# A change to a kernel

A Trainium2 kernel in raw Bass. Each change is traced through the code before it is run; then its result is given, and at the end why.

## The inputs

The reference program's inputs, by name, type and shape:

~~~text
x: float32 [4, 1024, 512]
ctx_1024: float32 [4, 1024, 512]
L0_xattn_Wq: float32 [512, 512]
L0_xattn_Wk: float32 [512, 512]
L0_xattn_Wv: float32 [512, 512]
L0_xattn_bv: float32 [512]
L0_xattn_Wo: float32 [512, 512]
L0_xattn_bo: float32 [512]
L0_ffn_controller: float32 [512, 32, 4]
L0_ffn_f1: float32 [512, 32, 4, 32]
L0_ffn_bias: float32 [32, 4, 32]
L0_ffn_f2: float32 [32, 4, 32, 512]
~~~

## The kernel

This version passes the check below. Parts that the changes do not touch are left out, as marked.

~~~python
from contextlib import ExitStack
import concourse.bass as bass
from concourse import mybir
F32 = mybir.dt.float32
F32R = mybir.dt.float32r
BF16 = mybir.dt.bfloat16
ALU = mybir.AluOpType
ACT = mybir.ActivationFunctionType
AX = mybir.AxisListType
P = 128
B, S, D = 4, 1024, 512
H, HD = 16, 32
HG = 4
NG = H // HG
T = B * S
CH = 512
NCH = T // CH
KD = D // P
TT = CH // P
E, ES = 32, 4
NE = E * ES
F = 32
GT = E
# ... lines 24 to 27 left out
MASKED = -1e30
# ... lines 29 to 43 left out
def project(nc, a, m):
    with ExitStack() as ctx:
        def sb(name, shape, dt):
            return ctx.enter_context(nc.sbuf_tensor(name, shape, dt))
        def sem(name):
            return ctx.enter_context(nc.semaphore(name))
# ... lines 50 to 53 left out
        ident = sb("ident", [P, P], F32)
        x_in = sb("x_in", [P, TT, D], F32)
        xn = sb("xn", [P, TT, D], F32)
        c_in = sb("c_in", [P, KD, CH], F32)
        c_hi = sb("c_hi", [P, KD, CH], F32R)
        c_lo = sb("c_lo", [P, KD, CH], F32R)
        t_hi = sb("t_hi", [P, KD, CH], F32R)
        t_lo = sb("t_lo", [P, KD, CH], F32R)
        k_hi = sb("k_hi_s", [P, NG, CH], F32R)
        k_lo = sb("k_lo_s", [P, NG, CH], F32R)
        q_hi = sb("q_hi_s", [P, NG, CH], F32R)
        q_lo = sb("q_lo_s", [P, NG, CH], F32R)
# ... lines 66 to 75 left out
        bank = ctx.enter_context(nc.psum_tensor("p1_bank", [P, 8, 512], F32))
# ... lines 77 to 102 left out
        with nc.Block() as block:
            @block.sync
            def _(sp):
                sp.dma_start(x_in[:], xr[0]).then_inc(x_loaded, 16)
                sp.dma_start(ident[:], a.ident).then_inc(consts_in, 16)
                sp.dma_start(bv_row[:], a.bv.unsqueeze(0).broadcast_to([P, D])).then_inc(consts_in, 16)
# ... lines 109 to 129 left out
                with sp.Fori(0, NCH - 1) as c:
# ... lines 131 to 136 left out
            def _(act):
                def weight_hi(n):
                    i = W_ORDER[n]
                    act.wait_ge(w_in[i], 16)
                    act.copy(w_hi[:, i], w_raw[:, i]).then_inc(w_hi_done, 1)
# ... lines 142 to 144 left out
                def next_chunk_hi(c, first):
# ... lines 146 to 148 left out
                    act.copy(c_hi[:], c_in[:]).then_inc(c_hi_done, 1)
# ... lines 150 to 152 left out
                def body(c, first, last):
                    for k in range(KD):
                        act.wait_ge(filled, c * GPC + k + 1)
                        act.copy(t_hi[:, k], bank[:, k]).then_inc(hi_done, 1)
# ... lines 157 to 159 left out
                    for g in range(NG):
# ... lines 161 to 163 left out
                        act.copy(k_hi[:, g], bank[:, 4 + g]).then_inc(hi_done, 1)
# ... lines 165 to 167 left out
                    for g in range(NG):
# ... lines 169 to 171 left out
                        act.copy(q_hi[:, g], bank[:, 4 + g]).then_inc(hi_done, 1)
                body(0, True, False)
                with act.Fori(1, NCH - 1) as c:
# ... lines 175 to 177 left out
            def _(dve):
# ... lines 179 to 181 left out
                def ln_rstd(c, n):
                    dve.wait_ge(sd_ready, c + 1)
                    link(c, n, dve.reciprocal(r0[:], sd[:]))
                    link(c, n + 1, dve.tensor_tensor(r1[:], r0[:], r0[:], ALU.mult))
                    link(c, n + 2, dve.tensor_tensor(r2[:], r1[:], ve[:], ALU.mult))
                    link(c, n + 3, dve.tensor_scalar(r1[:], r2[:], -0.5, 1.5, ALU.mult, ALU.add))
# ... lines 188 to 196 left out
                def stats_all(c):
# ... lines 198 to 205 left out
                    link(c, 3, dve.tensor_scalar(ve[:], mv[:, :, 1], EPS, None, ALU.add))
# ... lines 207 to 217 left out
                def body(c, first, last):
# ... lines 219 to 229 left out
                                          ALU.subtract).then_inc(lo_done, 1)
                    if not last:
                        stats_all(c + 1)
                    for t in range(TT):
                        dve.wait_ge(filled, c * GPC + 8 + t + 1)
                        if not first and t == 0:
                            dve.wait_ge(v_stored, 16 * c)
                        dve.tensor_tensor(v_out[:, t], bank[:, t], bv_row[:], ALU.add).then_inc(lo_done, 1)
                        if not last and t == 0:
                            ln_rstd(c + 1, 4)
                        if not last:
                            ln_apply(c + 1, t, False)
                    if not last:
                        ctx_lo(c + 1, False)
                    for g in range(NG):
                        dve.wait_ge(hi_done, c * APC + 8 + g + 1)
                        dve.tensor_tensor(q_lo[:, g], bank[:, 4 + g], q_hi[:, g].bitcast(F32),
                                          ALU.subtract).then_inc(lo_done, 1)
                body(0, True, False)
                with dve.Fori(1, NCH - 1) as c:
                    body(c, False, False)
                body(NCH - 1, False, True)
            @block.tensor
            def _(pe):
                pe.wait_ge(consts_in, 32)
                def split_product(out, lhs, rhs):
                    for k in range(KD):
                        (lh, ll), (rh, rl) = lhs(k), rhs(k)
                        pe.matmul(out, lh, rh, start=(k == 0), stop=False)
                        pe.matmul(out, lh, rl, start=False, stop=False)
                        mm = pe.matmul(out, ll, rh, start=False, stop=(k == KD - 1))
                    mm.then_inc(filled, 1)
                def body(c, first):
                    pe.wait_ge(xn_ready, c * TT + TT)
                    for k in range(KD):
                        if not first:
                            pe.wait_ge(lo_done, (c - 1) * GPC + 8 + k + 1)
                        for t in range(TT):
                            mm = pe.transpose(bank[:, k, t * P:(t + 1) * P], xn[:, t, k * P:(k + 1) * P], ident[:])
                        mm.then_inc(filled, 1)
                    pe.wait_ge(c_lo_done, c + 1)
                    if first:
                        pe.wait_ge(w_lo_done, 1)
                    for g in range(NG):
                        if not first:
                            pe.wait_ge(lo_done, (c - 1) * GPC + 12 + g + 1)
                        split_product(bank[:, 4 + g],
                                      lambda k: [w[:, 1, k, g * P:(g + 1) * P] for w in (w_hi, w_lo)],
                                      lambda k: [c_hi[:, k], c_lo[:, k]])
                    if first:
                        pe.wait_ge(w_lo_done, 2)
                    for t in range(TT):
                        pe.wait_ge(lo_done, c * GPC + t + 1)
                        split_product(bank[:, t],
                                      lambda k: [x[:, k, t * P:(t + 1) * P] for x in (c_hi, c_lo)],
                                      lambda k: [w_hi[:, 2, k], w_lo[:, 2, k]])
                    if first:
                        pe.wait_ge(w_lo_done, 3)
                    for g in range(NG):
                        pe.wait_ge(lo_done, c * GPC + 4 + g + 1)
                        split_product(bank[:, 4 + g],
                                      lambda k: [w[:, 0, k, g * P:(g + 1) * P] for w in (w_hi, w_lo)],
                                      lambda k: [t_hi[:, k], t_lo[:, k]])
                body(0, True)
                with pe.Fori(1, NCH) as c:
                    body(c, False)
def attend(nc, a, m):
    NIT = B * NG
    ST = S // P
    SLOTS = 3
    R = 3 * HD
    STEPS = [(0, 0), (0, 3), (0, 1), (0, 2)] + [(1, j) for j in (4, 0, 5, 1, 6, 2, 7, 3)]
    NS = len(STEPS)
    WIDTH = [CH * (sh + 1) - max(CH * sh, P * j) for sh, j in STEPS]
    DIAG = [k for k, (sh, j) in enumerate(STEPS) if P * j >= CH * sh]
    CHUNKS = []
    for h in range(HG):
        for i in range(ST):
            if i >= 4:
                CHUNKS.append((h, i, 0, CH, False))
# ... lines 310 to 321 stand in the diff
        def sem(name):
            return ctx.enter_context(nc.semaphore(name))
        ks = [sb(f"k_stack{i}", [P, HG, S], F32R) for i in range(SLOTS)]
# ... lines 325 to 341 stand in the diff
        MX, OB, DB = 4, 6, 7
        const_in = sem("const_in")
        const_ready = sem("const_ready")
        row_ready = sem("row_ready")
        loaded = [sem(f"loaded{i}") for i in range(SLOTS)]
        scored = sem("scored")
        exp_done = sem("exp_done")
        masked = sem("masked")
        step_done = sem("step_done")
        mx_filled = sem("mx_filled")
        mx_read = sem("mx_read")
        mx_ready = sem("mx_ready")
        mx_turned = sem("mx_turned")
# ... lines 355 to 361 stand in the diff
            b, g = it // NG, it % NG
            for stack, parts in ((ks[slot], (m.k_hi, m.k_lo, m.k_hi)), (qs[slot], (m.q_hi, m.q_hi, m.q_lo))):
                for r, part in enumerate(parts):
                    src = part.rearrange("g (h p) (b s) -> b g p h s", p=HD, b=B)[b, g]
                    eng.dma_start(stack[r * HD:(r + 1) * HD].bitcast(F32), src).then_inc(loaded[slot], 16)
            src = m.v.rearrange("(b t p) (g n) -> b g p t n", b=B, p=P, g=NG)[b, g]
            eng.dma_start(vt[slot][:], src).then_inc(loaded[slot], 16)
# ... lines 369 to 375 stand in the diff
                def place_max(it, slot):
                    sp.wait_ge(m_row_ready, it)
                    sp.dma_start(qs[slot][R:R + 1].rearrange("p h s -> p (h s)").bitcast(F32),
                                 m_row[:].bitcast(F32)).then_inc(m_placed, 16)
                def store(it, half, n):
                    sp.wait_ge(divided, n)
                    sp.dma_start(m.o.rearrange("g p (b s) -> b g p s", b=B)[it // NG, it % NG][:, half * CH:(half + 1) * CH],
                                 o_n[:, half]).then_inc(o_stored[half], 16)
                def body(it, slot, first, last, more):
                    prev = held(sp, it - 1)
                    ahead = held(sp, it + 2)
                    steps, two_it = held(sp, it * NS), held(sp, it * 2)
                    this_half, place_at = held(sp, it * 2 - 1), held(sp, it + 2)
                    if more:
                        if not first:
                            sp.wait_ge(step_done, steps)
                        load(sp, ahead, (slot + 2) % SLOTS)
                    if not first:
                        store(prev, 0, this_half)
                        store(prev, 1, two_it)
                    if not last:
                        place_max(place_at, (slot + 1) % SLOTS)
                place_max(1, 0)
                body(0, 0, True, False, True)
                with sp.Fori(0, (NIT - 4) // SLOTS) as g:
                    for u in range(SLOTS):
                        body(g * SLOTS + (1 + u), (1 + u) % SLOTS, False, False, True)
                for it in range(NIT - 3, NIT):
                    body(it, it % SLOTS, False, it == NIT - 1, it + 2 < NIT)
                store(NIT - 1, 0, 2 * NIT - 1)
                store(NIT - 1, 1, 2 * NIT)
                for half in range(2):
# ... lines 408 to 417 stand in the diff
                    first_tile = STEPS[k][1] == 0
                    e0 = ident[:, 0:1]
                    for h in range(HG):
                        pool.wait_ge(exp_done, (it * NS + k) * HG + h + 1)
                        pool.tensor_tensor(pt[:, k % 2, h, 0:1], e0, e0, ALU.mult if first_tile else ALU.subtract)
                        part = pt[:, k % 2, h, 1:P]
# ... lines 424 to 430 stand in the diff
                def body(it, first, second):
                    for k in DIAG:
                        mask(it, k)
                        if k == 0 and not first:
                            divide(it - 1, 0, second)
                        if k == 8 and not first:
                            divide(it - 1, 1, second)
                body(0, True, False)
                body(1, False, True)
                with pool.Fori(2, NIT) as it:
                    body(it, False, False)
                divide(NIT - 1, 0, False)
                divide(NIT - 1, 1, False)
            @block.vector
# ... lines 445 to 483 stand in the diff
                    act.wait_ge(mx_turned, it + 1)
                    if not first:
                        act.wait_ge(m_placed, it * 16)
                    act.activation(m_row[:], bank[0:HG * ST, MX, 0:P], ACT.Copy, scale=-1.0).then_inc(m_row_ready, 1)
                def take(it, half, first):
                    act.wait_ge(step_done, it * NS + (4 if half == 0 else NS))
# ... lines 490 to 496 stand in the diff
                        for h in range(HG):
                            act.wait_ge(scored, (it * NS + k) * HG + h + 1)
                            if h == 0 and not (first and k < 2):
                                act.wait_ge(step_done, it * NS + k - 1)
                            act.activation(pt[:, k % 2, h, 0:w], bank[:, h, 0:w], ACT.Exp,
                                           scale=SCALE).then_inc(exp_done, 1)
                        if k == 0 and not first:
                            take(it - 1, 1, False) if not isinstance(it, int) or it > 1 else take(0, 1, True)
                        if k == 4:
                            take(it, 0, first)
                        if k == MAX_STEPS and not last:
                            negate(it + 1, False)
                negate(0, True)
                body(0, True, False)
                body(1, False, False)
                with act.Fori(2, NIT - 1) as it:
                    body(it, False, False)
                body(NIT - 1, False, True)
# ... lines 515 to 521 stand in the diff
                        pe.wait_ge(m_row_ready, it)
                    ring = 4 if first else 2
                    if not (first and n < ring):
# ... lines 525 to 536 stand in the diff
                def scores(it, k, slot, first, heads):
                    sh, j = STEPS[k]
                    s0 = max(CH * sh, P * j)
                    w = CH * (sh + 1) - s0
                    if k == 0 and heads[0] == 0:
                        pe.wait_ge(m_placed, it * 16 + 16)
                    for h in heads:
                        if not (first and k == 0):
                            pe.wait_ge(exp_done, (it * NS + k - 1) * HG + h + 1)
                        pe.matmul(bank[:, h, 0:w], ks[slot][0:R + 1, h, j * P:(j + 1) * P],
                                  qs[slot][0:R + 1, h, s0:s0 + w], start=True, stop=True).then_inc(scored, 1)
                def values(it, k, slot, first):
                    sh, j = STEPS[k]
                    s0 = max(CH * sh, P * j)
# ... lines 551 to 557 stand in the diff
                        else:
                            pe.wait_ge(exp_done, (it * NS + k) * HG + h + 1)
                        pe.matmul(bank[h * HD:(h + 1) * HD, OB, c0:c0 + w], vt[slot][:, j, h * HD:(h + 1) * HD],
                                  pt[:, k % 2, h, 0:w], start=(k in (0, 4)), stop=(k in (3, NS - 1)),
                                  tile_position=(0, h * HD), skip_group_check=True)
                def sums(k):
                    sh, j = STEPS[k]
                    c0 = max(0, P * j - CH * sh)
                    w = CH - c0
                    for h in range(HG):
                        mm = pe.matmul(bank[h * HD:(h + 1) * HD, DB, c0:c0 + w], ones[:],
                                       pt[:, k % 2, h, 0:w], start=(k in (0, 4)), stop=(k in (3, NS - 1)),
                                       tile_position=(0, h * HD), skip_group_check=True)
                    mm.then_inc(step_done, 1)
                def body(it, slot, first, last, load_count):
                    nslot = (slot + 1) % SLOTS
                    for k in range(NS):
                        due = []
                        if not last:
                            if k == 0:
                                pe.wait_ge(loaded[nslot], load_count)
                            if k < MAX_STEPS:
                                due = list(range(DUE[k], DUE[k + 1]))
                        def some(parts_left):
                            for _ in range(-(-len(due) // parts_left)):
                                chunk(it + 1, due.pop(0), nslot, False)
# ... lines 584 to 599 stand in the diff
                turn(0)
                pe.wait_ge(row_ready, SLOTS)
                scores(0, 0, 0, True, range(HG))
                body(0, 0, True, False, LOADS)
                with pe.Fori(0, (NIT - 4) // SLOTS) as g:
                    for u in range(SLOTS):
                        body(g * SLOTS + (1 + u), (1 + u) % SLOTS, False, False,
                             (g + (2 + u) // SLOTS + 1) * LOADS)
                for it in range(NIT - 3, NIT):
                    body(it, it % SLOTS, False, it == NIT - 1, ((it + 1) // SLOTS + 1) * LOADS)
def dispatch(nc, a, m, inner):
    NT = S // P
    GB = S // GT
    GQ = P // GT
    CHAIN = 7
    with ExitStack() as ctx:
        def sb(name, shape, dt):
            return ctx.enter_context(nc.sbuf_tensor(name, shape, dt))
        def sem(name):
            return ctx.enter_context(nc.semaphore(name))
        f1 = sb("f1_sb", [P, KD, NE * F], F32)
        disp = sb("disp_t", [P, KD, NE, GB], F32)
        wo_raw = disp[:, 0, 0:NE // 2].rearrange("p e g -> p (e g)").rearrange("p (k n) -> p k n", k=KD)
        wo_hi = sb("wo_hi", [P, KD, D], F32R)
        wo_lo = sb("wo_lo", [P, KD, D], F32R)
        ctl = sb("ctl", [P, KD, NE], F32)
        bo_row = sb("bo_row", [P, D], F32)
        bias = sb("bias_sb", [P, E4], F32)
        ident = sb("ident3", [P, P], F32)
        tie = sb("tie", [P, GT], F32)
        blocks = sb("blocks3", [P, GQ], F32)
        o_raw = sb("o_raw", [P, 2, KD, P], F32)
        o_hi = sb("o_hi", [P, 2, KD, P], F32R)
        o_lo = sb("o_lo", [P, 2, KD, P], F32R)
        xb = sb("xb", [P, 2, D], F32)
        x2 = sb("x2", [P, 2, D], F32)
        xn = sb("xn3", [P, D], F32)
        xn_hi = sb("xn_hi", [P, 2, D], F32R)
        xn_lo = sb("xn_lo", [P, 2, D], F32R)
        xn_t = sb("xn_t", [P, 2, KD, P], F32)
        stats = sb("stats3", [P, 6], F32)
        mv = sb("mv3", [P, 2], F32)
        ve = sb("ve3", [P, 1], F32)
        sd = sb("sd3", [P, 1], F32)
        r0 = sb("r03", [P, 1], F32)
        r1 = sb("r13", [P, 1], F32)
        rstd = sb("rstd3", [P, 1], F32)
        gate = sb("gate3", [P, 1], F32)
        logits = sb("logits", [P, P], F32)
        best = sb("best", [P, GQ], F32)
        pick_t = sb("pick_t", [P, 2, P], F32)
        pick = sb("pick", [P, 2, GQ, NE], F32R)
        bank = ctx.enter_context(nc.psum_tensor("p3_bank", [P, 8, 512], F32))
        A, TB, LB, DB, EB, FB = 0, 2, 3, 4, 5, (7, 4)
        const_in = sem("c3_in")
        f1_in = sem("f1_in")
        wo_split = sem("wo_split")
        o_loaded = [sem(f"o_loaded{i}") for i in range(2)]
        x_loaded = [sem(f"x3_loaded{i}") for i in range(2)]
        x2_stored = [sem(f"x2_stored{i}") for i in range(2)]
        pick_stored = [sem(f"pick_stored{i}") for i in range(2)]
        o_hi_done = sem("o_hi_done")
        o_lo_done = sem("o_lo_done")
        xb_done = sem("xb_done")
        attended = sem("attended")
        x2_done = sem("x2_done")
        chain = sem("chain3")
        sd_done = sem("sd3_done")
        xn_done = sem("xn3_done")
        xn_hi_done = sem("xn3_hi_done")
        xn_lo_done = sem("xn3_lo_done")
        turned = sem("turned")
        xn_t_done = sem("xn_t_done")
        routed = sem("routed")
        tie_done = sem("tie_done")
        best_done = sem("best_done")
        pick_t_done = sem("pick_t_done")
        pick_turned = sem("pick_turned")
        pick_done = sem("pick_done")
        gathered = sem("gathered")
# ... lines 680 to 687 left out
        with nc.Block() as block:
            @block.sync
            def _(sp):
                for dst, src in ((wo_raw, a.wo_t.rearrange("(k p) n -> p k n", p=P)),
                                 (ident[:], a.ident), (ctl[:], a.controller.rearrange("(k p) n -> p k n", p=P)),
                                 (bo_row[:], a.bo.unsqueeze(0).broadcast_to([P, D])),
                                 (tie[:], a.tie_row.unsqueeze(0).broadcast_to([P, GT])),
                                 (blocks[:], a.block_cols), (bias[:], a.bias_col)):
                    sp.dma_start(dst, src).then_inc(const_in, 16)
# ... lines 697 to 709 left out
                with sp.Fori(1, B) as b:
# ... lines 711 to 717 left out
            def _(pool):
                pool.wait_ge(const_in, 16 * 7)
# ... lines 720 to 723 left out
                def x_part(b, n):
                    pool.wait_ge(x_loaded[n % 2], (b * (NT // 2) + n // 2) * 16 + 16)
                    pool.tensor_tensor(xb[:, n % 2], xb[:, n % 2], bo_row[:], ALU.add).then_inc(xb_done, 1)
# ... lines 727 to 740 left out
                with pool.Fori(1, B - 1) as b:
# ... lines 742 to 744 left out
            def _(act):
                act.wait_ge(const_in, 16 * 7)
                act.copy(wo_hi[:], wo_raw).then_inc(wo_split, 1)
                def o_part(b, n, first):
# ... lines 749 to 751 left out
                    act.copy(o_hi[:, n % 2], o_raw[:, n % 2]).then_inc(o_hi_done, 1)
                def take(b, n, k):
# ... lines 754 to 756 left out
                    to = (n - 2) % NT
                    act.copy(disp[:, k, :, to * GQ:(to + 1) * GQ].rearrange("p e g -> p g e"),
                             bank[:, EB + k % 2].rearrange("p (g e) -> p g e", g=GQ)).then_inc(taken_a, 1)
                def slot(b, n, first, last):
# ... lines 761 to 764 left out
                    if middle:
# ... lines 766 to 768 left out
                        act.copy(xn_t[:, (n - 1) % 2], bank[:, TB]).then_inc(xn_t_done, 1)
# ... lines 770 to 778 left out
                    if head:
# ... lines 780 to 783 left out
                        act.copy(xn_hi[:, n % 2], xn[:]).then_inc(xn_hi_done, 1)
                o_part(0, 0, True)
                for n in range(NT):
                    slot(0, n, True, False)
                with act.Fori(1, B - 1) as b:
                    for n in range(NT):
                        slot(b, n, False, False)
                for n in range(NT):
                    slot(B - 1, n, False, True)
                for n in range(2):
                    slot(B, n, False, True)
# ... lines 795 to 798 left out
            def _(dve):
                dve.wait_ge(const_in, 16 * 7)
# ... lines 801 to 806 left out
                def choose(b, i, n, first):
# ... lines 808 to 810 left out
                    dve.tensor_tensor(logits[:].rearrange(grouped, g=GQ),
                                      bank[:, LB, 0:P].rearrange(grouped, g=GQ),
                                      tie[:].unsqueeze(1).broadcast_to([P, GQ, GT]),
                                      ALU.add).then_inc(tie_done, 1)
                    dve.wait_ge(tie_done, i - 1)
                    dve.tensor_reduce(best[:], logits[:].rearrange(grouped, g=GQ), AX.X,
# ... lines 817 to 821 left out
                    dve.tensor_tensor(pick_t[:, n % 2].rearrange(grouped, g=GQ),
                                      logits[:].rearrange(grouped, g=GQ),
                                      best[:].unsqueeze(2).broadcast_to([P, GQ, GT]),
# ... lines 825 to 828 left out
                    dve.tensor_tensor(pick[:, n % 2],
                                      bank[:, DB, 0:NE].unsqueeze(1).broadcast_to([P, GQ, NE]),
                                      blocks[:].unsqueeze(2).broadcast_to([P, GQ, NE]),
                                      ALU.mult).then_inc(pick_done, 1)
                def slot(b, n, first):
                    i = b * NT + n
                    head, _, tail = stages(b, n)
                    if tail:
                        choose(b, i, n, first)
                    if head:
# ... lines 839 to 842 left out
                        dve.tensor_tensor(x2[:, n % 2], bank[:, A + n % 2], xb[:, n % 2],
                                          ALU.add).then_inc(x2_done, 1)
# ... lines 845 to 848 left out
                        dve.tensor_scalar(ve[:], mv[:, 1:2], EPS, None, ALU.add).then_inc(chain, 1)
                    if tail:
                        dve.wait_ge(gathered, (i - 2) * KD + 2)
                        to = (n - 2) % NT
                        dve.tensor_copy(disp[:, 1, :, to * GQ:(to + 1) * GQ].rearrange("p e g -> p g e"),
                                        bank[:, EB + 1].rearrange("p (g e) -> p g e", g=GQ)).then_inc(taken_v, 1)
                    if head:
                        dve.wait_ge(sd_done, i + 1)
                        link(i, 4, dve.reciprocal(r0[:], sd[:]))
                        link(i, 5, dve.scalar_tensor_tensor(r1[:], r0[:], r0[:, 0:1], ve[:], ALU.mult, ALU.mult))
                        link(i, 6, dve.tensor_scalar(r1[:], r1[:], -0.5, 1.5, ALU.mult, ALU.add))
# ... lines 860 to 867 left out
                def layer_one(b):
                    for half in range(2):
                        es = slice(half * (E4 // 2), (half + 1) * (E4 // 2))
                        dve.wait_ge(hidden, b * 2 + half - 1)
                        to = inner[:, es, :].rearrange("p e (b g) -> p b e g", b=B)[:, b - 1]
                        dve.tensor_tensor(to, bank[:, FB[half]].rearrange("p (e g) -> p e g", g=GB),
                                          bias[:, es].unsqueeze(2).broadcast_to([P, E4 // 2, GB]),
                                          ALU.add).then_inc(biased, 1)
                        dve.wait_ge(biased, b * 2 + half - 1)
                        dve.tensor_scalar(to, to, 0.0, None, ALU.max).then_inc(relued, 1)
                for n in range(NT):
                    slot(0, n, True)
                with dve.Fori(1, B) as b:
                    for n in range(NT):
                        slot(b, n, False)
                for n in range(2):
                    slot(B, n, False)
            @block.tensor
            def _(pe):
                pe.wait_ge(wo_split, 2)
                def project_out(n, ks):
                    for k in ks:
# ... lines 890 to 892 left out
                        mm = pe.matmul(bank[:, A + n % 2], ol, wo_hi[:, k], start=False, stop=(k == KD - 1))
                    return mm
                def gather(i, n, first, ks):
                    for k in ks:
                        oldest = first and n == 2
                        if k == 0 and not oldest:
                            pe.wait_ge(taken_a, (i - 2) * 3 - 1)
                        if k == 1 and not oldest:
# ... lines 901 to 910 left out
                def slot(b, n, first):
# ... lines 912 to 918 left out
                    if tail:
# ... lines 920 to 924 left out
                        pe.transpose(bank[:, DB, 0:P], pick_t[:, n % 2], ident[:]).then_inc(pick_turned, 1)
                    if head:
                        project_out(n, range(KD // 2, KD)).then_inc(attended, 1)
                    if middle:
# ... lines 929 to 931 left out
                        for k in range(KD):
                            mm = pe.transpose(bank[:, TB, k * P:(k + 1) * P], xn[:, k * P:(k + 1) * P], ident[:])
                        mm.then_inc(turned, 1)
# ... lines 935 to 938 left out
                    if middle:
# ... lines 940 to 942 left out
                        for k in range(KD):
                            mm = pe.matmul(bank[:, LB, 0:P], ctl[:, k], xn_t[:, (n - 1) % 2, k],
                                           start=(k == 0), stop=(k == KD - 1))
                        mm.then_inc(routed, 1)
# ... lines 947 to 950 left out
                def layer_one(b):
# ... lines 952 to 954 left out
                    for half in range(2):
                        for e in range(E4 // 2):
                            for k in range(KD):
                                for q in range(4):
                                    es = q * E4 + half * (E4 // 2) + e
                                    mm = pe.matmul(bank[q * F:(q + 1) * F, FB[half], e * GB:(e + 1) * GB],
# ... lines 961 to 963 left out
                        mm.then_inc(hidden, 1)
                for n in range(NT):
                    slot(0, n, True)
                with pe.Fori(1, B) as b:
                    for n in range(NT):
                        slot(b, n, False)
                for n in range(2):
                    slot(B, n, False)
def expand(nc, a, m, inner):
    GB = S // GT
    NT = S // P
    GQ = P // GT
    RING = 4
# ... lines 977 to 980 left out
    with ExitStack() as ctx:
        def sb(name, shape, dt):
            return ctx.enter_context(nc.sbuf_tensor(name, shape, dt))
        def sem(name):
            return ctx.enter_context(nc.semaphore(name))
# ... lines 986 to 996 left out
        bank = ctx.enter_context(nc.psum_tensor("p4_bank", [P, 8, 512], F32))
# ... lines 998 to 1020 left out
        with nc.Block() as block:
            @block.sync
            def _(sp):
# ... lines 1024 to 1049 left out
                with sp.Fori(1, B) as b:
# ... lines 1051 to 1055 left out
            def _(pool):
                pool.wait_ge(c_in, 16)
                def prepare(b, j, first):
                    if j % 2 == 0:
# ... lines 1060 to 1063 left out
                        src = values[:, b, j:j + 2].unsqueeze(2).broadcast_to([P, 2, 4, GB])
                        pool.tensor_tensor(d_lo[:, j // 2 % 2], src,
                                           blocks[:].unsqueeze(1).unsqueeze(3).broadcast_to([P, 2, 4, GB]),
# ... lines 1067 to 1073 left out
                with pool.Fori(1, B) as b:
# ... lines 1075 to 1077 left out
            def _(act):
                def prepare(b, j, first):
                    if j == 0:
# ... lines 1081 to 1083 left out
                        act.copy(in_hi[:], values[:, b]).then_inc(in_hi_done, 1)
# ... lines 1085 to 1092 left out
                    act.copy(w_hi[:, j % RING], f2[:, j]).then_inc(w_hi_done, 1)
                def body(b, first, last):
                    for j in range(E4):
# ... lines 1096 to 1100 left out
                        if j % 2 == 0:
# ... lines 1102 to 1104 left out
                            act.copy(stage[:, j % STAGE], bank[:, j % RING]).then_inc(staged_a, 1)
# ... lines 1106 to 1108 left out
                with act.Fori(1, B - 1) as b:
# ... lines 1110 to 1112 left out
            def _(dve):
                dve.wait_ge(c_in, 16)
                def prepare(b, j, first):
                    if j % 2 == 0:
# ... lines 1117 to 1122 left out
                        src = in_hi[:, j:j + 2].bitcast(F32).unsqueeze(2).broadcast_to([P, 2, 4, GB])
                        dve.tensor_tensor(d_hi[:, j // 2 % 2], src,
                                          blocks[:].unsqueeze(1).unsqueeze(3).broadcast_to([P, 2, 4, GB]),
# ... lines 1126 to 1129 left out
                def add(b):
                    dve.wait_ge(x_in, b * NT * 16)
                    for n in range(NT):
                        dve.wait_ge(summed, (b - 1) * NT + n + 1)
                        dve.tensor_tensor(x2[:, n], bank[:, RING + n % RING], x2[:, n], ALU.add).then_inc(added, 1)
                def body(b, first, last):
                    for j in range(E4):
# ... lines 1137 to 1146 left out
                        if j == COMBINE and not first:
                            add(b)
# ... lines 1149 to 1151 left out
                with dve.Fori(1, B - 1) as b:
                    body(b, False, False)
                body(B - 1, False, True)
                add(B)
            @block.tensor
            def _(pe):
                def make(b, j, first):
# ... lines 1159 to 1166 left out
                    to, r = bank[:, j % RING], j % RING
                    dh, dl = (d[:, j // 2 % 2, j % 2].rearrange("p q g -> p (q g)") for d in (d_hi, d_lo))
                    pe.matmul(to, dh, w_hi[:, r], start=True, stop=False)
                    pe.matmul(to, dh, w_lo[:, r], start=False, stop=False)
                    pe.matmul(to, dl, w_hi[:, r], start=False, stop=True).then_inc(made, 1)
                def combine(b, oldest):
# ... lines 1173 to 1175 left out
                    for n in range(NT):
                        if not (oldest and n < RING):
                            pe.wait_ge(added, (b - 1) * NT + n - RING + 1)
                        for g in range(GQ):
                            mm = pe.matmul(bank[g * GT:(g + 1) * GT, RING + n % RING],
                                           pick[:, n, g * GT:(g + 1) * GT], y[:, n * GQ + g],
                                           start=True, stop=True, tile_position=(0, g * GT))
                        mm.then_inc(summed, 1)
# ... lines 1184 to 1190 left out
                with pe.Fori(2, B) as b:
                    body(b, False)
                combine(B, False)
def build(nc, a, m, phases=(1, 2, 3, 4)):
# ... lines 1195 to 1198 left out
    with nc.sbuf_tensor("inner", [P, E4, NGR], F32) as inner:
# ... lines 1200 to 1202 left out
def layout(**inputs):
# ... lines 1204 to 1209 left out
    ban = np.where(r[:, None] >= r[None, :], np.float32(MASKED), np.float32(0))
    ban0 = ban.copy()
    ban0[0, 0] = 0.0
    out = {
        "x": arr(i["x"]),
        "ctx_t": arr(ctx.reshape(NCH, CH, D).transpose(0, 2, 1)),
# ... lines 1216 to 1225 left out
        "ident": np.eye(P, dtype=np.float32),
        "mask_st": arr(np.stack([ban.T, ban0.T])),
# ... lines 1228 to 1244 left out
~~~

## The check

Each version is built for the chip and then run in the instruction-level simulator with its race detector on. The run must end, and the outputs must be finite and agree with the reference within bounds. A version can fail by a data race, a semaphore race, a deadlock, NaN or inf, wrong values, a read of memory that it has not written, or a refusal by the build. The simulator fills memory that was never written with NaN and refuses most reads of bytes that still belong to an earlier tile. The race detector takes semaphore waits and drains, with what follows from them, as order. Queue order serves between TensorE's matmuls and transposes, except in the row-tile case below; on another engine it does not order a compute instruction's write after an earlier compute instruction's read, whatever the distance. It also counts as data races, when nothing orders them, two engines on one PSUM bank and 32-partition quadrant, reads included; two matmuls from different row tiles of one tiling mode into one bank and quadrant; and two Pool instructions in which different Q7 cores both read or both write the same 16 partitions, the cores being counted from each operand's start partition. A wait on an engine's compute instruction covers its earlier compute instructions. Most reads of SBUF or PSUM bytes last written under another tensor's name are refused, padding included.

## Change 1, to the kernel above

~~~diff
--- before.py
+++ after.py
@@ -310,12 +310,11 @@
             t0 = CH * (i // 4)
             CHUNKS.append((h, i, t0, (i + 1) * P - t0, True))
     NC = len(CHUNKS)
+    TRIED = [sum(w for *_, w, diag in CHUNKS[:n] if diag) for n in range(NC)]
     MAX_STEPS = 9
     LOADS = 7 * 16
     DUE = [NC * sum(WIDTH[:k]) // sum(WIDTH[:MAX_STEPS]) for k in range(MAX_STEPS + 1)]
-    RP = 8
-    RW = CH // RP
-    AFTER = {6 + 3 * q: q for q in range(RP)}
+    NB = CH // 32
     with ExitStack() as ctx:
         def sb(name, shape, dt):
             return ctx.enter_context(nc.sbuf_tensor(name, shape, dt))
@@ -325,17 +324,18 @@
         qs = [sb(f"q_stack{i}", [P, HG, S], F32R) for i in range(SLOTS)]
         vt = [sb(f"v_tile{i}", [P, ST, P], F32) for i in range(SLOTS)]
         pt = sb("p_t", [P, 2, HG, CH], F32)
-        mask_f = sb("mask_f", [P, 2, P], F32)
-        mask_st = sb("mask_st", [P, 2, P], BF16)
+        ban = sb("ban", [P, CH], F32)
+        ban0 = sb("ban0", [P, P], F32)
+        tried = sb("tried", [P, sum(w for *_, w, diag in CHUNKS if diag)], BF16)
         ident = sb("ident2", [P, P], F32)
-        ident_b = sb("ident_b", [P, P], BF16)
         ones = sb("ones", [P, HD], F32)
         mx_a = sb("mx_a", [P, HG * ST], F32)
         mx_b = sb("mx_b", [P, HG * ST], F32)
         mx = sb("mx", [P, HG * ST], F32)
         m_row = sb("m_row", [HG * ST, P], F32R)
         o_sb = sb("o_sb", [P, 2, CH], F32)
-        d_sb = sb("d_sb", [P, 2, CH], F32)
+        d_t = sb("d_t", [P, 2, NB, 32], F32)
+        r_t = sb("r_t", [P, 2, NB], F32)
         r_sb = sb("r_sb", [P, 2, CH], F32)
         o_n = sb("o_n", [P, 2, CH], F32)
         bank = ctx.enter_context(nc.psum_tensor("p2_bank", [P, 8, 512], F32))
@@ -355,7 +355,9 @@
         m_row_ready = sem("m_row_ready")
         m_placed = sem("m_placed")
         o_read = sem("o_read")
+        d_read = sem("d_read")
         inverted = sem("inverted")
+        spread = sem("spread")
         divided = sem("divided")
         o_stored = [sem(f"o_stored{i}") for i in range(2)]
         def load(eng, it, slot):
@@ -369,7 +371,8 @@
         with nc.Block() as block:
             @block.sync
             def _(sp):
-                sp.dma_start(mask_f[:], a.mask_st.rearrange("v s t -> s v t")).then_inc(const_in, 16)
+                sp.dma_start(ban[:, CH - P:CH], a.mask_st[0]).then_inc(const_in, 16)
+                sp.dma_start(ban0[:], a.mask_st[1]).then_inc(const_in, 16)
                 sp.dma_start(ident[:], a.ident).then_inc(const_in, 16)
                 load(sp, 0, 0)
                 load(sp, 1, 1)
@@ -408,10 +411,7 @@
                     sp.wait_ge(o_stored[half], 16 * NIT)
             @block.gpsimd
             def _(pool):
-                pool.wait_ge(const_in, 32)
-                pool.tensor_copy(ident_b[:], ident[:]).then_inc(const_ready, 1)
-                pool.tensor_copy(mask_st[:], mask_f[:]).then_inc(const_ready, 1)
-                pool.wait_ge(const_ready, 4)
+                pool.wait_ge(const_in, 48)
                 for i in range(SLOTS):
                     pool.memset(ks[i][R:R + 1].bitcast(F32), 1.0).then_inc(row_ready, 1)
                 def mask(it, k):
@@ -424,7 +424,8 @@
                         pool.affine_select(part, part, [[1, P - 1]], ALU.is_ge, 0.0, base=0,
                                            channel_multiplier=-1).then_inc(masked, 1)
                 def divide(it, half, first):
-                    pool.wait_ge(inverted, (it * 2 + half) * RP + RP)
+                    pool.wait_ge(spread, it * 2 + half + 1)
+                    pool.wait_ge(o_read, it * 2 + half + 1)
                     if not first:
                         pool.wait_ge(o_stored[half], it * 16)
                     pool.tensor_tensor(o_n[:, half], o_sb[:, half], r_sb[:, half], ALU.mult).then_inc(divided, 1)
@@ -445,39 +446,48 @@
             def _(dve):
                 dve.memset(ones[:], 1.0).then_inc(const_ready, 1)
                 dve.memset(mx_b[:], -3e38).then_inc(const_ready, 1)
-                dve.wait_ge(const_ready, 4)
-                def invert(hf, half, q, first):
-                    if q == 0:
-                        dve.wait_ge(o_read, hf * 2 + 2)
-                        if not first:
-                            dve.wait_ge(divided, hf - 1)
-                    dve.reciprocal(r_sb[:, half, q * RW:(q + 1) * RW], d_sb[:, half, q * RW:(q + 1) * RW]
-                                   ).then_inc(inverted, 1)
-                def maxima(it, first, older, older_first):
+                dve.memset(ban[:, 0:CH - P], 0.0).then_inc(const_ready, 1)
+                dve.wait_ge(const_in, 48)
+                dve.wait_ge(const_ready, 3)
+                def invert(it, half, first):
+                    n = it * 2 + half
+                    dve.wait_ge(step_done, it * NS + (4 if half == 0 else NS))
+                    dve.transpose(d_t[:, half].rearrange("p b c -> p (b c)"), bank[:, DB]).then_inc(d_read, 1)
+                    dve.wait_ge(d_read, n + 1)
+                    dve.reciprocal(r_t[:, half], d_t[:, half, :, 0]).then_inc(inverted, 1)
+                    if not first:
+                        dve.wait_ge(divided, n - 1)
+                    dve.wait_ge(inverted, n + 1)
+                    dve.transpose(r_sb[:, half], r_t[:, half].unsqueeze(2).broadcast_to([P, NB, 32])
+                                  ).then_inc(spread, 1)
+                def maxima(it, first, older, older_first, oldest):
                     for n, (h, i, t0, w, diag) in enumerate(CHUNKS):
+                        if n == 0 and older:
+                            invert(it - 2, 1, oldest)
+                        if n == DUE[4] and not first:
+                            invert(it - 1, 0, older_first)
                         if n == 0 and not first:
                             dve.wait_ge(mx_ready, it)
                         dve.wait_ge(mx_filled, it * NC + n + 1)
-                        to = mx_a if t0 == 0 else mx_b
-                        dve.tensor_reduce(to[:, h * ST + i:h * ST + i + 1], bank[:, MX + n % (4 if first else 2), 0:w], AX.X,
-                                          ALU.max).then_inc(mx_read, 1)
-                        if n in AFTER and older:
-                            invert(it * 2 - 3, 1, AFTER[n], older_first)
+                        to = (mx_a if t0 == 0 else mx_b)[:, h * ST + i:h * ST + i + 1]
+                        got = bank[:, MX + n % (4 if first else 2), 0:w]
+                        if diag:
+                            dve.tensor_tensor_reduce(tried[:, TRIED[n]:TRIED[n] + w], got, ban0[:] if i == 0 else ban[:, CH - w:CH],
+                                                     1.0, -3e38, ALU.add, ALU.max, to).then_inc(mx_read, 1)
+                        else:
+                            dve.tensor_reduce(to, got, AX.X, ALU.max).then_inc(mx_read, 1)
                     dve.wait_ge(mx_read, it * NC + NC)
                     if not first:
                         dve.wait_ge(mx_turned, it)
                     dve.tensor_tensor(mx[:], mx_a[:], mx_b[:], ALU.max).then_inc(mx_ready, 1)
-                    if not first:
-                        for q in range(RP):
-                            invert(it * 2 - 2, 0, q, not older)
-                maxima(0, True, False, False)
-                maxima(1, False, False, False)
-                maxima(2, False, True, True)
-                with dve.Fori(3, NIT) as it:
-                    maxima(it, False, True, False)
-                for hf in range(2 * NIT - 3, 2 * NIT):
-                    for q in range(RP):
-                        invert(hf, hf % 2, q, False)
+                maxima(0, True, False, False, False)
+                maxima(1, False, False, True, False)
+                maxima(2, False, True, False, True)
+                for it in range(3, NIT):
+                    maxima(it, False, True, False, False)
+                invert(NIT - 2, 1, False)
+                invert(NIT - 1, 0, False)
+                invert(NIT - 1, 1, False)
             @block.scalar
             def _(act):
                 def negate(it, first):
@@ -490,7 +500,6 @@
                     if not first:
                         act.wait_ge(divided, it * 2 + half - 1)
                     act.copy(o_sb[:, half], bank[:, OB]).then_inc(o_read, 1)
-                    act.copy(d_sb[:, half], bank[:, DB]).then_inc(o_read, 1)
                 def body(it, first, last):
                     for k, (sh, j) in enumerate(STEPS):
                         w = CH * (sh + 1) - max(CH * sh, P * j)
@@ -515,7 +524,8 @@
                 take(NIT - 1, 1, False)
             @block.tensor
             def _(pe):
-                pe.wait_ge(const_ready, 4)
+                pe.wait_ge(const_in, 48)
+                pe.wait_ge(const_ready, 3)
                 def chunk(it, n, slot, first):
                     h, i, t0, w, diag = CHUNKS[n]
                     if n == 0 and not first:
@@ -525,12 +535,8 @@
                         pe.wait_ge(mx_read, it * NC + n - ring + 1)
                     to = MX + n % ring
                     out = bank[:, to, 0:w]
-                    mm = pe.matmul(out, qs[slot][0:R, h, i * P:(i + 1) * P], ks[slot][0:R, h, t0:t0 + w],
-                                   start=True, stop=not diag)
-                    if diag:
-                        mm = pe.matmul(bank[:, to, w - P:w], ident_b[:], mask_st[:, 1 if i == 0 else 0],
-                                       start=False, stop=True)
-                    mm.then_inc(mx_filled, 1)
+                    pe.matmul(out, qs[slot][0:R, h, i * P:(i + 1) * P], ks[slot][0:R, h, t0:t0 + w],
+                              start=True, stop=True).then_inc(mx_filled, 1)
                 def turn(it):
                     pe.wait_ge(mx_ready, it + 1)
                     pe.transpose(bank[0:HG * ST, MX, 0:P], mx[:], ident[:]).then_inc(mx_turned, 1)
@@ -551,7 +557,8 @@
                     w = CH * (sh + 1) - s0
                     c0 = s0 - CH * sh
                     if k in (0, 4) and not (first and k == 0):
-                        pe.wait_ge(o_read, (it * 2 + sh) * 2)
+                        pe.wait_ge(o_read, it * 2 + sh)
+                        pe.wait_ge(d_read, it * 2 + sh)
                     for h in range(HG):
                         if k in DIAG:
                             pe.wait_ge(masked, (it * len(DIAG) + DIAG.index(k)) * HG + h + 1)
@@ -584,16 +591,14 @@
                         nxt = (it, k + 1, slot) if k < NS - 1 else None if last else (it + 1, 0, nslot)
                         if nxt:
                             scores(*nxt, False, (0, 1))
-                        some(4)
+                        some(2)
                         if nxt:
                             scores(*nxt, False, (2, 3))
                         if k == MAX_STEPS and not last:
                             turn(it + 1)
-                        some(3)
+                        some(1)
                         values(it, k, slot, first)
-                        some(2)
                         sums(k)
-                        some(1)
                 pe.wait_ge(loaded[0], LOADS)
                 for n in range(NC):
                     chunk(0, n, 0, True)
~~~

### Trace

1. The hunks in order.
 - Constants: `TRIED` and `NB = 16` are added; `RP`, `RW`, `AFTER` go.
 - Buffers: `ban`, `ban0`, `tried`, `d_t`, `r_t` replace `mask_f`, `mask_st`, `ident_b`, `d_sb`.
 - Semaphores: `d_read` and `spread` are added.
 - sync: three constant DMAs instead of two.
 - gpsimd: two copies are removed; `divide` waits on `spread` and `o_read`.
 - vector: `invert` becomes transpose, reciprocal, transpose; `maxima` uses `tensor_tensor_reduce` on diagonal chunks, and its loop is unrolled.
 - scalar: `take` loses the copy of bank `DB`.
 - tensor: the constant waits change, the mask matmul goes, the `o_read` counts halve, a `d_read` wait is added, and `some` is called twice.

2. Constants. `const_in` gets 3 × 16 = 48, and Pool, DVE and PE all wait for 48. `const_ready` gets three increments, all DVE memsets (`ones`, `mx_b`, `ban[:, 0:CH - P]`), and the waits say 3. No wait for 4 is left. The DMA fills `ban[:, 384:512]` and the memset fills 0:384, so they are disjoint. `ident` is read by Pool and PE after 48. Every byte of `ban` and `ban0` has a writer before its first read.

3. Space. `tried`: per head 2 × (128+256+384+512) = 2560, times 4 = 10240 bf16 = 20 KiB. `ks` and `qs` take 96, `vt` 12, `pt` 16, `o_sb`, `d_t`, `r_sb` and `o_n` 16, and the rest about 4. The sum is about 164 KiB. That is far below the roughly 208 KiB usable.

4. Mask values. Chunk rows are queries and columns keys. The old matmul added `mask_st[v]` through the identity to the last 128 columns.
 - `i == 0`: w = 128, and `ban0` is [P, 128].
 - `i = 1`: w = 256, `ban[:, 256:512]` is 128 zeros and then the mask.
 - `i = 4`: t0 = 512, w = 128, `ban[:, 384:512]`.
 
 The mask lands where it did. Scale 1.0 and seed -3e38 under max change nothing. Row 0 of block 4 gives about -1e30 in `mx_b`, and `mx_a` from the full chunk wins. `mx_a`/`mx_b` remain fp32; only the unused `tried` is bf16.

5. Legality of the new operands. `tensor_tensor_reduce` has one PSUM and one SBUF input, both starting at partition 0, so neither the one-PSUM-input rule nor the quadrant hang applies. The first transpose reads fp32 PSUM and writes SBUF. The Trainium skill gives the DVE transpose as 32×32 blocks with both dims divisible by 32; 128 and 512 are. It does not say whether a PSUM source is barred, though VectorE may read PSUM. The second takes [P, 16, 32] with step 0 into [P, 512]: equal counts, differing ranks. Whether the builder objects is not visible. This stays a residual risk.

6. Transpose mathematics. In quadrant h all 32 rows of bank `DB` hold the same sums, since `ones` has 32 columns. Then `d_t[32h+i, b, 0] = bank[32h, 32b+i]`, and `r_t[32h+i, b]` is its inverse. Broadcast over 32 and transposed, `r_sb[32h+j, 32b+i] = r_t[32h+i, b]`. This is the inverse for column 32b+i in every row. k=0 and k=4 both have c0 = 0, w = 512, so the bank is fully written.

7. Does PE overwrite `DB` or `OB` before the reads? Half 0 of `it` is read after `step_done >= it*12+4`. At k=4 PE waits for `o_read` and `d_read >= 2it+1`; at k=0, for 2it. Each half gives one increment of each, in order 0, 1, 2. For it=1: k=0 needs 2, halves (0,0) and (0,1); k=4 needs 3. ACT on bank 6 and DVE on bank 7 never share a bank. In the first round the ring of 4 uses banks 6 and 7, but `turn(0)` waits `mx_ready`, issued after all 48 reads. Closed.

8. Are DVE's own buffers reused too early? Let n be the half.
 - `d_t[half]` is rewritten by transpose n after reciprocal n-2; `dve.wait_ge(inverted, ...)` inside invert n-2 orders it.
 - `r_t[half]` is rewritten by reciprocal n after spread transpose n-2, and no DVE wait names `spread`. A race? `dve.wait_ge(d_read, n + 1)` stands just before the reciprocal. That increment comes from a later DVE instruction than the spread, and a wait covers earlier ones. Closed.
 - `r_sb[half]` was read by Pool's divide n-2; `dve.wait_ge(divided, n - 1)` covers it.
 - `tried` columns are distinct within a round, and `dve.wait_ge(mx_read, it * NC + NC)` separates rounds.
 - Reads after writes wait on `d_read` and `inverted`.

9. The first flags. `maxima(1, False, False, True, False)` runs `invert(0, 0, True)`. `maxima(2, False, True, False, True)` runs `invert(0, 1, True)` and then `invert(1, 0, False)`, waiting for `divided >= 1`. `maxima(15)` ends with (13,1) and (14,0), and the tail does (14,1), (15,0), (15,1). All 32 halves come once and in order.

10. Deadlock? WIDTH sums to 1280 over four steps and 3456 over nine, NC = 48, so DUE[4] = 17.
 - During PE's body(it-1), chunks 0..16 of `it` are issued in k=0..3.
 - DVE reads them and then, before chunk 17, waits for `step_done >= (it-1)*12+4`. `sums(3)` was issued before any k=4 chunk.
 - Chunk 19 needs the read of 17, so it needs that invert, which needs only earlier PE work.
 - The invert also needs `divided >= 2(it-1)-1`, which is (it-2, 0), done by Pool at k=0 of it-1.
 - `invert(it - 2, 1)` at n=0 precedes every wait on chunks of `it`. It needs the end of PE's body(it-2) and `divided >= 2(it-2)`, half (it-3,1), which Pool does at k=8 of body(it-2).
 - values(k=0) of it-1 needs `d_read >= 2(it-1)`, given by that same invert.
 
 In the last body, DVE's tail inverts supply `d_read` 30 and 31. No cycle.

11. Pool and ACT. `divide(it-1, 0)` at k=0 of `it` waits for `spread >= 2(it-1)+1`, from maxima(it). `divide(it-1, 1)` at k=8 waits for 2it, from the start of maxima(it+1), which PE's body(it) feeds; for it=15 the DVE tail gives it. `o_sb` is now covered explicitly by `pool.wait_ge(o_read, it * 2 + half + 1)`, replacing the order that `inverted` carried. In it=15, ACT's `take(15, 0)` waits for `divided >= 29`, Pool's k=0 work. These close.

12. PE chunks. `some(2)` issues half, rounded up, and `some(1)` the rest, before `values`; every due chunk goes out. One matmul with `start=True, stop=True` fills the bank and carries `mx_filled`, so 48 increments per round match `mx_filled >= it*NC+n+1`.

13. Weighing. No race, cycle, wrong count or unwritten read was found. The riskiest new access is the rewrite of `r_t`, closed by `dve.wait_ge(d_read, n + 1)`; the riskiest for PSUM is `DB`, closed by `pe.wait_ge(d_read, it * 2 + sh)`. What remains is whether the build takes the broadcast transpose and the bf16 scratch output. The forecast is a pass, with a refusal by the build as the main alternative.

Verdict before the run: it passes the check (chance of passing: 77 in 100).

### Result

The version passed the check. It also gave the right result on a Trainium2 chip.

## Why change 1 passed

A near version failed with a data race:

~~~text
RaceCondition: Single-core race (core 0)
WRITE(tried) without proper synchronization with prior op WRITE(tried) which is DVE instruction #295, but this WRITE is only synchronized with DVE instructions through #294.
Prior Instruction I-1638 : DVE TENSOR_TENSOR_REDUCE_ADD_MAX wait:S[mx_filled]>=1 out=[dt.float32@tried_set:[[1024, 128], [1, 128]], dt.float32@mx_a_set:[[32, 128], [1, 1]]] in=[dt.float32@p2_bank_set+2048:[[4096, 128], [1, 128]], dt.float32@ban0_set:[[128, 128], [1, 128]], -300000000000000000000000000000000000000, 1] isa_opcode=174 verify=True op_name=TENSOR_TENSOR_REDUCE_ADD_MAX rd1_en=True subdim=0 shape=CustomDveShape.TTSS imm2=0.0 row=1 perf_max=0 stateful=False 
[cut]
~~~

From that version to this one:

~~~diff
--- before.py
+++ after.py
@@ -311,4 +311,5 @@
             CHUNKS.append((h, i, t0, (i + 1) * P - t0, True))
     NC = len(CHUNKS)
+    TRIED = [sum(w for *_, w, diag in CHUNKS[:n] if diag) for n in range(NC)]
     MAX_STEPS = 9
     LOADS = 7 * 16
@@ -326,5 +327,5 @@
         ban = sb("ban", [P, CH], F32)
         ban0 = sb("ban0", [P, P], F32)
-        tried = sb("tried", [P, 2, CH], F32)
+        tried = sb("tried", [P, sum(w for *_, w, diag in CHUNKS if diag)], BF16)
         ident = sb("ident2", [P, P], F32)
         ones = sb("ones", [P, HD], F32)
@@ -472,5 +473,5 @@
                         got = bank[:, MX + n % (4 if first else 2), 0:w]
                         if diag:
-                            dve.tensor_tensor_reduce(tried[:, n % 2, 0:w], got, ban0[:] if i == 0 else ban[:, CH - w:CH],
+                            dve.tensor_tensor_reduce(tried[:, TRIED[n]:TRIED[n] + w], got, ban0[:] if i == 0 else ban[:, CH - w:CH],
                                                      1.0, -3e38, ALU.add, ALU.max, to).then_inc(mx_read, 1)
                         else:
~~~

The easiest place to break was the discarded elementwise output of `tensor_tensor_reduce`. The near version wrote `tried[:, n % 2, 0:w]`. The message gives the prior write: DVE, `wait:S[mx_filled]>=1`, into `tried`, which is chunk 0 of round 0. The later write is cut off; likely it is chunk 2, also in slot 0. In round 0 the ring is 4, so PE issues chunks 0 to 3 without waiting for `mx_read`, and DVE's `mx_filled` wait says nothing about its own earlier write. With ring 2, chunk n's fill waits for reads through n - 2, so that slot would be covered by the code (not run alone).

The rule comes from the check and the message: queue order on DVE is not counted as order between two writes. Nobody reads `tried`, yet its writes count.

This version writes `tried[:, TRIED[n]:TRIED[n] + w]`. The diagonal widths give offsets 0, 128, 384, 768, 1280 and so on, the last write ending at 10240, so no two writes of a round overlap. Between rounds, `dve.wait_ge(mx_read, it * NC + NC)` covers every write of the round before the next one starts. The new reuses of `d_t`, `r_t` and `r_sb` are held by the waits on `inverted`, `d_read` and `divided`, and bank `DB` by `pe.wait_ge(d_read, it * 2 + sh)`.

The trace in hindsight. Step 8 decided it: "`tried` columns are distinct within a round", plus the `mx_read` wait between rounds. Step 13 ranked `r_t` as the riskiest new access, while the near run shows `tried` was the fragile one.

Recounted: 2560 columns a head and 10240 in all, NC = 48, widths 1280 and 3456, DUE[4] = 17, 32 inverts.

The result settles the doubts of steps 5 and 13: the build takes the transpose out of PSUM, the broadcast source of differing rank and the bf16 scratch output, and the chip run gave right results with them. The build found the space that step 3 counted.

To carry over. When an instruction gains a throwaway output inside a loop on VectorE, check that each write of it is disjoint from the earlier ones or follows a wait that covers them, and test this in the first round, where a deeper PSUM ring leaves out waits.
